# A change to a kernel

A Trainium2 kernel in raw Bass. Each change is traced through the code before it is run; then its result is given, and at the end why.

## The inputs

From the reference program:

~~~python
kernel_name = 'mk_early_fusion_d2_tok_img768_r4_3024fa'
~~~

The reference program's inputs, by name, type and shape:

~~~text
x: float32 [16, 3, 128, 128]
txt: float32 [16, 32, 192]
L0_tok_ln_weight: float32 [3840]
L0_tok_ln_bias: float32 [3840]
L0_tok_proj_weight: float32 [192, 3840]
L0_tok_proj_bias: float32 [192]
L0_attn_W_reduce: float32 [192, 96]
L0_attn_b_reduce: float32 [96]
L0_attn_W_qkv: float32 [96, 288]
L0_attn_b_qkv: float32 [288]
L0_attn_W_proj: float32 [96, 192]
L0_attn_b_proj: float32 [192]
L0_ffn_w_router: float32 [192, 8]
L0_ffn_wi: float32 [8, 192, 768]
L0_ffn_wo: float32 [8, 768, 192]
L1_attn_w_qkv: float32 [576, 192]
L1_attn_w_proj: float32 [192, 192]
L1_attn_b_proj: float32 [192]
L1_ffn_slot_params: float32 [192, 8, 4]
L1_ffn_scale: float32 []
L1_ffn_W_down: float32 [8, 192, 24]
L1_ffn_b_down: float32 [8, 24]
L1_ffn_W_up: float32 [8, 24, 192]
L1_ffn_b_up: float32 [8, 192]
~~~

## The kernel

This version passes the check below. Parts that the changes do not touch are left out, as marked.

~~~python
from contextlib import ExitStack
import concourse.bass as bass
from concourse import mybir
ALU = mybir.AluOpType
ACT = mybir.ActivationFunctionType
F32 = mybir.dt.float32
AX_X = mybir.AxisListType.X
B, C, IMG, PATCH = 16, 3, 128, 16
SIDE = IMG // PATCH
IMG_TOK = SIDE * SIDE
TXT_TOK = 32
N = IMG_TOK + TXT_TOK
D = 192
HD = D // 2
PAIRS = B // 2
# ... lines 16 to 28 left out
E, F = 8, 768
S = 2 * N
CAP = int(2 * 1.25 * S / E)
# ... lines 32 to 34 left out
NS, PS_, HS = 8, 4, 24
NP = NS * PS_
LN_EPS = 1e-5
L1_EPS = 1e-12
L2_EPS = 1e-6
TINY = 1e-18
# ... lines 41 to 47 left out
def build(nc, xin, xhalo, txt, wtok, wtok2, lnw, lnb, tokbias, consts, wred, bred, wqkv0, bqkv0, wproj0, bproj0,
          wrouter, wi, wo, wq1, wkv1, wproj1, bproj1, slots, lscale, wdown, bdown, wup, bup, out):
    with ExitStack() as ctx:
        def sb(name, shape, dt=F32):
            return ctx.enter_context(nc.sbuf_tensor("sb_" + name, shape, dt))
        sems = {}
        def sem(name):
            if name not in sems:
                sems[name] = ctx.enter_context(nc.semaphore(name))
            return sems[name]
        PS = ctx.enter_context(nc.psum_tensor("banks", [128, 8, 512], F32))
# ... lines 59 to 64 left out
        shared = sb("w_tok_e_out", [128, PAIRS * E // 2, D])
# ... lines 66 to 69 left out
        shared2 = sb("tok_xeT", [128, 2 * E * PAIRS * CAP])
        nx = 2 * KT * 128
        x_k = shared2[:, 0:nx].rearrange("k (q t n) -> k q t n", q=2, t=KT)
        x_sq = shared2[:, nx:2 * nx].rearrange("k (q t n) -> k q t n", q=2, t=KT)
        w_eff = shared2[:, 2 * nx:2 * nx + KT * (D + 1)].rearrange("k (t n) -> k t n", t=KT)
# ... lines 75 to 87 left out
        mv = sb("mv", [N, 4, 2])
        rs_tmp = sb("rs_tmp", [128, 8, 4])
        rs = sb("rs", [128, 4])
# ... lines 91 to 117 left out
        xeT = shared2[0:HD].rearrange("k (a e g c) -> k a e g c", a=2, e=E, g=PAIRS)
# ... lines 119 to 121 left out
        e_out = shared[:].rearrange("s (g e) d -> s g e d", g=PAIRS)
# ... lines 123 to 132 left out
        den = sb("den", [HD, 2, 6, 4])
        slot_raw = sb("slot_raw", [HD, 2, NP])
        slot_sq = sb("slot_sq", [HD, 2, NP])
        slot_n = sb("slot_n", [HD, 2, NP])
        slot_s = sb("slot_s", [HD, 6, 2 * PS_])
        l_scale = sb("l_scale", [HD, 1])
        w_down = sb("w_down", [HD, 2, D])
# ... lines 140 to 147 stand in the diff
        dspT = sb("dspT", [128, N])
        d_st = sb("d_st", [128, 3])
        dsp = sb("dsp", [N, 4 * NP])
        x_tT = shared3[:, 0:2 * B * NP].rearrange("k (a s) -> k a s", a=2)
        hidS = shared4[0:HD, 4608:4608 + 2 * B * NP].rearrange("k (a s) -> k a s", a=2)
        y_t = shared2[:, 0:4 * D].rearrange("s (j d) -> s j d", j=4)
        ident = const("ident")
# ... lines 155 to 157 left out
        def flip(dst, src):
            rows = src.shape[0]
            return nc.tensor.transpose(dst, src, ident[0:rows, 0:rows])
        block = ctx.enter_context(nc.Block())
        @block.sync
        def _(sp):
# ... lines 164 to 175 left out
            with sp.Fori(1, PAIRS // 2) as i:
                for q in range(2):
                    sp.wait_ge(sem("tok_ps"), i * 2 + (q - 1))
                    sp.dma_start(x_k[:, q, 0:KT - 1], xin[bass.ds(i * 2 + q, 1)]).then_inc(sem(f"x_in{q}"), 16)
                    sp.dma_start(x_k[0:HALO2, q, KT - 1], xhalo[bass.ds(i * 2 + q, 1)]).then_inc(sem(f"x_in{q}"), 16)
# ... lines 181 to 185 left out
            for dst, src in [(w_q1[:], wq1), (w_kv1[:], wkv1), (w_proj1[:], wproj1),
                             (b_proj1[:], bproj1.partition_broadcast(N)), (slot_raw[:], slots),
                             (l_scale[:], lscale.partition_broadcast(HD)), (w_down[:], wdown), (b_down[:], bdown),
                             (w_up[:], wup), (b_up[:], bup)]:
                sp.dma_start(dst, src).then_inc(sem("layer1_in"), 16)
            with sp.Fori(0, E // 2) as i:
                for q in range(2):
                    sp.wait_ge(sem("eo_ps"), i * 4 + 2 * q + 2)
                    sp.dma_start(wi_sl[:, q], wi[bass.ds(i * 2 + q, 1)]).then_inc(sem(f"wexp_in{q}"), 16)
                    sp.dma_start(wo_sl[:, q], wo[bass.ds(i * 2 + q, 1)]).then_inc(sem(f"wexp_in{q}"), 16)
# ... lines 196 to 201 left out
        def _(gp):
# ... lines 203 to 209 left out
            gp.tensor_copy(w_eff[:, :, D], const("mult")).then_inc(sem("mult_ready"), 1)
            gp.wait_ge(sem("attn0_in"), 16 * 7)
            def keep_normalized(i):
                gp.wait_ge(sem("r_xn"), i * 4 + 4)
                gp.tensor_copy(xn2_all[:, bass.ds(i * 4, 4), :], xnr[:]).then_inc(sem("r_kept"), 1)
            with gp.Fori(0, B // 4) as i:
                gp.wait_ge(sem("a_xn"), i * 4 + 4)
                for p in range(4):
                    hp = h_all[:, bass.ds(i * 4 + (4 + p), 1), :]
                    gp.tensor_tensor(hp, hp, b_proj0[:].unsqueeze(1), ALU.add).then_inc(sem("h_biased"), 1)
                keep_normalized(i)
            keep_normalized(B // 4)
            with gp.Fori(0, PAIRS // 2) as i:
                for q in range(2):
# ... lines 224 to 226 left out
                    gp.tensor_copy(x_disp[:, q], xn2[:, bass.ds(i * 4 + 2 * q, 2), :]).then_inc(sem("xdisp"), 1)
            gp.wait_ge(sem("layer1_in"), 16 * 10)
            gp.wait_ge(sem("xeT"), 2 * PAIRS + 4)
            gp.memset(shared3[:], 0.0).then_inc(sem("pads_zero"), 1)
            with gp.Fori(0, B // 4) as i:
                gp.wait_ge(sem("b_xn"), i * 4 + 4)
                for p in range(4):
                    hp = h[:, bass.ds(i * 4 + p, 1), :]
                    gp.tensor_tensor(hp, hp, b_proj1[:].unsqueeze(1), ALU.add).then_inc(sem("h_biased"), 1)
        @block.tensor
        def _(pe):
            pe.sem_inc(sem("disp_ps"), 4)
            pe.sem_inc(sem("eo_ps"), 4)
            pe.sem_inc(sem("b_h"), 2)
# ... lines 241 to 266 left out
                        mm = nc.tensor.matmul(PS[:, 2 + q, 200:201], x_sq[0:rows, q, t], const("mult")[0:rows, t:t + 1],
                                              start=(t == 0), stop=(t == KT - 1))
# ... lines 269 to 382 left out
            pe.wait_ge(sem("xeT"), 2 * PAIRS + 4)
# ... lines 384 to 406 left out
            pe.wait_ge(sem("layer1_in"), 16 * 10)
            def turn_comb(i):
                for q in range(2):
                    for p in range(2):
                        pe.wait_ge(sem("comb"), i * 4 + 2 * q + p + 1)
                        for ep in range(E // 2):
                            mm = flip(PS[:, 4 * q + p, ep * N:(ep + 1) * N],
                                      comb[:, q, p, 2 * ep:2 * ep + 2].rearrange("t e c -> t (e c)"))
                        mm.then_inc(sem("combT_ps"), 1)
            def combine(i):
                for q in range(2):
                    for p in range(2):
                        pe.wait_ge(sem("combT"), i * 4 + 2 * q + p + 1)
                        for ep in range(E // 2):
                            mm = nc.tensor.matmul(PS[0:N, 4 * q + 2, p * D:(p + 1) * D], combT[:, q, p, ep],
                                                  e_out[:, bass.ds(i * 2 + q, 1), ep].rearrange("s g d -> s (g d)"),
                                                  start=(ep == 0), stop=(ep == E // 2 - 1))
                    mm.then_inc(sem("moe_ps"), 1)
            def linear_inputs(i):
                for q in range(2):
                    pe.wait_ge(sem("b_xn"), i * 4 + 2 * q + 2)
                    for p in range(2):
                        for kh in range(2):
                            mm = flip(PS[0:HD, 4 * q + 3, (kh * 2 + p) * N:(kh * 2 + p + 1) * N],
                                      xn[:, 2 * q + p, kh * HD:(kh + 1) * HD])
                    mm.then_inc(sem("b_xnT_ps"), 1)
                for q in range(2):
                    pe.wait_ge(sem("b_xnT"), i * 2 + q + 1)
                    pe.wait_ge(sem("b_h"), i * 2 + q + 1)
                    for p in range(2):
                        for kh in range(2):
                            mm = nc.tensor.matmul(PS[0:N, 4 * q + p, 0:2 * D], xnT[:, q, kh, p * N:(p + 1) * N],
                                                  w_kv1[:, kh], start=(kh == 0), stop=(kh == 1))
                        mm.then_inc(sem("b_kv_ps"), 1)
                    for mh in range(2):
                        for kh in range(2):
                            mm = nc.tensor.matmul(PS[0:HD, 4 * q + 2, mh * 2 * N:(mh + 1) * 2 * N],
                                                  w_q1[:, kh, mh * HD:(mh + 1) * HD], xnT[:, q, kh],
                                                  start=(kh == 0), stop=(kh == 1))
# ... lines 446 to 477 left out
            LAST = B // 4 - 1
            turn_comb(0)
            combine(0)
            with pe.Fori(0, LAST) as i:
                linear_inputs(i)
                pe.wait_ge(sem("b_kv"), i * 4 + 4)
                pe.wait_ge(sem("b_absk"), i * 4 + 4)
                turn_comb(i + 1)
                keys_values(i)
                pe.wait_ge(sem("b_q1T"), i * 2 + 2)
                combine(i + 1)
                linear_outputs(i)
            linear_inputs(LAST)
# ... lines 491 to 524 stand in the diff
                    mm = nc.tensor.matmul(PS[0:HD, mh], w_down[:, kh, mh * HD:(mh + 1) * HD], x_tT[:, kh],
                                          start=(kh == 0), stop=(kh == 1))
                mm.then_inc(sem("s_hid_ps"), 1)
            pe.wait_ge(sem("s_hidm"), 2)
            for j in range(4):
                if j >= 2:
                    pe.wait_ge(sem("s_yt"), j - 1)
                for mh in range(2):
# ... lines 533 to 535 left out
            for b in range(B):
# ... lines 537 to 540 left out
                rows = slice(p * NP, (p + 1) * NP)
                nc.tensor.matmul(PS[0:N, 4 + b % 4, 0:D], cmbT[rows, j], y_t[rows, j], start=True,
                                 stop=True).then_inc(sem("s_y_ps"), 1)
        @block.scalar
        def _(act):
            def rsqrt_seed(var, tmp, dst, eps, done):
                nc.scalar.activation(tmp, var, ACT.Ln, bias=eps).then_inc(sem("act_ln"), 1)
                act.wait_ge(sem("act_ln"), done)
                return nc.scalar.activation(dst, tmp, ACT.Exp, scale=-0.5)
            act.sem_inc(sem("xeT"), 4)
            act.sem_inc(sem("hidT"), 2)
            eps = eps_col[:, 0:1]
            act.preload_act_table_set("natural_log_exp_and_others")
            act.wait_ge(sem("eps_ready"), 2)
            with act.Fori(0, PAIRS // 2) as i:
                for q in range(2):
# ... lines 557 to 560 left out
                    rsqrt_seed(tok_stat[:, 3:4], tok_stat[:, 4:5], tok_stat[:, 5:6], eps,
                               i * 2 + q + 1).then_inc(sem("tok_seed"), 1)
            LN0 = PAIRS
            act.wait_ge(sem("attn0_in"), 16 * 7)
            act.wait_ge(sem("pads_zero"), 4)
            def norm_seed(i):
                act.wait_ge(sem("a_mv"), i * 4 + 4)
                rsqrt_seed(mv[:, :, 1], rs_tmp[0:N, 0], rs_tmp[0:N, 1], eps[0:N],
                           i * 2 + LN0 + 1).then_inc(sem("a_seed"), 1)
            def route_seed(i):
                act.wait_ge(sem("r_mv"), i * 4 + 4)
                rsqrt_seed(mv[:, :, 1], rs_tmp[0:N, 0], rs_tmp[0:N, 1], eps[0:N],
                           i * 2 + LN0 + 2).then_inc(sem("r_seed"), 1)
            def route_drain(i):
                for q in range(2):
                    act.wait_ge(sem("r_xnT_ps"), i * 2 + q + 1)
                    nc.scalar.copy(xnT[:, q].rearrange("k a t -> k (a t)"), PS[0:HD, 4 * q + 3, 0:4 * N]
                                   ).then_inc(sem("r_xnT"), 1)
                for q in range(2):
                    act.wait_ge(sem("r_logit_ps"), i * 2 + q + 1)
                    nc.scalar.copy(logits_all[:, bass.ds(i * 4 + 2 * q, 2), :],
# ... lines 582 to 584 left out
            with act.Fori(0, B // 4) as i:
                for q in range(2):
                    act.wait_ge(sem("a_xnT_ps"), i * 2 + q + 1)
                    nc.scalar.copy(xnT[:, q].rearrange("k a t -> k (a t)"), PS[0:HD, 4 * q, 0:4 * N]).then_inc(sem("a_xnT"), 1)
                route_seed(i)
                for q in range(2):
                    act.wait_ge(sem("a_xr_ps"), i * 2 + q + 1)
                    nc.scalar.activation(xrT[:, q], PS[0:C1, 4 * q + 1, 0:2 * N], ACT.Identity, bias=b_red[:]
                                         ).then_inc(sem("a_xrT"), 1)
                    nc.scalar.activation(xr_rep[:, q], PS[0:C1, 4 * q + 1, 0:2 * N].rearrange("c (a t) -> c a t", t=SEG)
                                         .unsqueeze(2).to_broadcast([C1, 2 * SEGS, GRP, SEG]), ACT.Identity, bias=b_red[:]
                                         ).then_inc(sem("a_xrT"), 1)
                for q in range(2):
                    act.wait_ge(sem("a_kexp"), i * 2 + q + 1)
                    nc.scalar.activation(qT[:, q, :, :, 0:SEG],
                                         PS[0:C1, 4 * q, 0:2 * N].rearrange("c (p s t) -> c p s t", p=2, s=SEGS),
                                         ACT.Identity, bias=b_qkv0[:, 0:1]).then_inc(sem("a_qT"), 1)
                for q in range(2):
                    act.wait_ge(sem("a_sub"), i * 2 + q + 1)
                    nc.scalar.activation(prob[:, q], prob[:, q], ACT.Exp, scale=SCALE0).then_inc(sem("a_exp"), 1)
                route_drain(i)
                norm_seed(i + 1)
                for q in range(2):
                    for p in range(2):
                        act.wait_ge(sem("a_probT_ps"), i * 4 + 2 * q + p + 1)
                        nc.scalar.copy(probT[:, q, p].rearrange("k g t -> k (g t)"),
                                       PS[0:GRP * SEG, 4 * q + (0 if p else 3), 0:NGRP * 128]).then_inc(sem("a_probT"), 1)
                for q in range(2):
                    act.wait_ge(sem("a_oT_ps"), i * 2 + q + 1)
                    nc.scalar.activation(oT[:, q], PS[0:C1, 4 * q + 1, 0:2 * N], ACT.Identity, bias=b_qkv0[:, 2:3]
# ... lines 615 to 621 stand in the diff
                for q in range(2):
                    for dh in range(2):
                        act.wait_ge(sem("disp_ps"), i * 4 + 2 * q + dh + 5)
# ... lines 625 to 630 stand in the diff
                        act.wait_ge(sem("hid_ps"), i * 2 * FT + q * FT + f + 1)
                        if f == 0:
                            act.wait_ge(sem("eo_ps"), i * 4 + 2 * q + 2)
                        nc.scalar.activation(hidT[:, q, f], PS[:, f % 2, 0:SLOTS], ACT.Relu).then_inc(sem("hidT"), 1)
            def drain_comb(i):
                for q in range(2):
                    for p in range(2):
                        act.wait_ge(sem("combT_ps"), i * 4 + 2 * q + p + 1)
                        nc.scalar.copy(combT[:, q, p].rearrange("s e t -> s (e t)"), PS[:, 4 * q + p, 0:E // 2 * N]
                                       ).then_inc(sem("combT"), 1)
            def linear_seed(i):
                act.wait_ge(sem("b_mv"), i * 4 + 4)
                rsqrt_seed(mv[:, :, 1], rs_tmp[0:N, 0], rs_tmp[0:N, 1], eps[0:N], i + LN1 + 1).then_inc(sem("b_seed"), 1)
            def drain_inputs(i):
                for q in range(2):
# ... lines 646 to 651 stand in the diff
                        nc.scalar.activation(abs_k[:, q, p], PS[0:N, 4 * q + p, 0:D], ACT.Abs).then_inc(sem("b_absk"), 1)
                    act.wait_ge(sem("b_q_ps"), i * 2 + q + 1)
                    nc.scalar.copy(q1T[:, q].rearrange("k a t -> k (a t)"), PS[0:HD, 4 * q + 2, 0:4 * N]).then_inc(sem("b_q1T"), 1)
            def drain_outputs(i):
                for q in range(2):
# ... lines 657 to 696 stand in the diff
        @block.vector
        def _(ve):
            def refine(var, eps, seed, t, dst, base, per, i, k):
                def tick(ins, j):
                    ins.then_inc(sem("dve_newton"), 1)
                    ve.wait_ge(sem("dve_newton"), i * (4 * per) + (base + 4 * k + j))
                tick(ve.scalar_tensor_tensor(t[0], var, eps, seed, ALU.add, ALU.mult), 1)
                tick(ve.tensor_tensor(t[1], t[0], seed, ALU.mult), 2)
                tick(ve.tensor_scalar(t[2], t[1], -0.5, 1.5, ALU.mult, ALU.add), 3)
                tick(ve.tensor_tensor(dst, t[2], seed, ALU.mult), 4)
            ve.sem_inc(sem("e_out"), 4)
            ve.memset(eps_col[:, 0:1], LN_EPS).then_inc(sem("eps_ready"), 1)
# ... lines 709 to 712 left out
            for t in range(KT - 1):
                shifts = range(5 * t, 5 * t + 5) if t < KT_IN else range(5 * t, 5 * t + 1)
                for k in shifts:
# ... lines 716 to 718 left out
                    if k == shifts[0]:
                        ins = ve.tensor_scalar(dst, w_tok[:, k], ln_w[:, k:k + 1], None, ALU.mult)
                    else:
                        ve.wait_ge(sem("fold"), n)
                        ins = ve.scalar_tensor_tensor(dst, w_tok[:, k], ln_w[:, k:k + 1], dst, ALU.mult, ALU.add)
                    if k == shifts[-1]:
                        ins.then_inc(sem("w_eff"), 1)
                    else:
                        ins.then_inc(sem("fold"), 1)
                        n += 1
            ve.wait_ge(sem("wtok2_in"), 16)
            ve.tensor_scalar(w_eff[0:HALO2, KT - 1, 0:D], w_tok2[:], ln_w[0:HALO2, W_TILES:W_TILES + 1], None,
                             ALU.mult).then_inc(sem("w_eff"), 1)
            ve.wait_ge(sem("bias_row_ps"), 1)
            ve.wait_ge(sem("tokbias_in"), 16)
            ve.tensor_tensor(bias_row[:], PS[:, 0, 0:D], tok_bias[:], ALU.add).then_inc(sem("bias_row"), 1)
# ... lines 735 to 739 left out
            with ve.Fori(0, PAIRS // 2) as i:
                for q in range(2):
                    ps = PS[:, 2 + q]
                    ve.wait_ge(sem("tok_ps"), i * 2 + q + 1)
                    ve.tensor_scalar(st[:, 0:1], ps[:, D:D + 1], -1.0 / PATCH_DIM, None, ALU.mult).then_inc(sem("tok_m"), 1)
                    ve.tensor_scalar(st[:, 1:2], ps[:, 200:201], 1.0 / PATCH_DIM, None, ALU.mult).then_inc(sem("tok_m"), 1)
                    ve.wait_ge(sem("tok_m"), i * 6 + q * 3 + 2)
                    ve.tensor_tensor(st[:, 2:3], st[:, 0:1], st[:, 0:1], ALU.mult).then_inc(sem("tok_m"), 1)
                    ve.wait_ge(sem("tok_m"), i * 6 + q * 3 + 3)
                    ve.tensor_tensor(st[:, 3:4], st[:, 1:2], st[:, 2:3], ALU.subtract).then_inc(sem("tok_var"), 1)
                    ve.scalar_tensor_tensor(tok_mid[:], col_sum[:], st[:, 0:1], ps[:, 0:D], ALU.mult, ALU.add
                                            ).then_inc(sem("tok_mid"), 1)
                    ve.wait_ge(sem("tok_seed"), i * 2 + q + 1)
                    refine(st[:, 3:4], LN_EPS, st[:, 5:6], [st[:, 6:7], st[:, 7:8], st[:, 8:9]], st[:, 9:10], 0, 2, i, q)
                    ve.wait_ge(sem("tok_mid"), i * 2 + q + 3)
                    for p in range(2):
                        rows = slice(p * IMG_TOK, (p + 1) * IMG_TOK)
                        ve.scalar_tensor_tensor(h[0:IMG_TOK, bass.ds(i * 4 + 2 * q + p, 1), :].rearrange("t b d -> t (b d)"),
                                                tok_mid[rows], st[rows, 9:10], bias_row[rows], ALU.mult, ALU.add
                                                ).then_inc(sem("h_tok"), 1)
            NW0 = 4 * PAIRS
            def moments(i, np_, name, base, per, at=4):
                stand(ve)
                for p in range(np_):
                    ve.bn_stats(stat6[:, p], h_all[:, bass.ds(i * np_ + (at + p), 1), :].rearrange("t b d -> t (b d)")
                                ).then_inc(sem("stat6"), 1)
                for p in range(np_):
                    ve.wait_ge(sem("stat6"), i * per + (base + p + 1))
                    stand(ve)
                    ve.bn_aggr(mv[:, p], stat6[:, p]).then_inc(sem(name + "_mv"), 1)
            def normalize(i, np_, name, dst, scale, at=4):
                for p in range(np_):
                    ve.tensor_scalar(dst[:, p], h_all[:, bass.ds(i * np_ + (at + p), 1), :].rearrange("t b d -> t (b d)"),
                                     mv[:, p, 0:1], scale[0:N, p:p + 1], ALU.subtract, ALU.mult).then_inc(sem(name), 1)
            tmp4 = [rs_tmp[0:N, 2], rs_tmp[0:N, 3], rs_tmp[0:N, 4]]
# ... lines 775 to 777 left out
            hm = const("headmask", C1).unsqueeze(2).to_broadcast([C1, GRP, 2 * N])
            vm = const("vmask", GRP * SEG)
            every_key = [128, NGRP, 2 * GRP, SEG]
            def norm_rest(i):
                ve.wait_ge(sem("a_seed"), i + 1)
                refine(mv[:, :, 1], LN_EPS, rs_tmp[0:N, 1], tmp4, rs[0:N], NW0, 2, i, 0)
                normalize(i, 4, "a_xn", xn, rs)
            def route_norm(i):
                moments(i, 4, "r", 4, 8, at=0)
                ve.wait_ge(sem("r_seed"), i + 1)
                refine(mv[:, :, 1], LN_EPS, rs_tmp[0:N, 1], tmp4, rs[0:N], NW0, 2, i, 1)
                normalize(i, 4, "r_xn", xnr, rs, at=0)
            ve.wait_ge(sem("pads_zero"), 4)
            moments(0, 4, "a", 0, 8)
            norm_rest(0)
            with ve.Fori(0, B // 4) as i:
                route_norm(i)
                for q in range(2):
                    ve.wait_ge(sem("a_qk_ps"), i * 2 + q + 1)
                    ve.scalar_tensor_tensor(k_exp[:, q], PS[0:C1, 4 * q, 2 * N:4 * N].unsqueeze(1).to_broadcast([C1, GRP, 2 * N]),
                                            b_qkv0[:, 1:2], hm, ALU.add, ALU.mult).then_inc(sem("a_kexp"), 1)
                for q in range(2):
                    for p in range(2):
                        ve.wait_ge(sem("a_v_ps"), i * 4 + 2 * q + p + 1)
                        ve.tensor_tensor(v_exp[:, q, p].rearrange("k s (g c) -> k (s g) c", g=NGRP),
                                         PS[0:GRP * SEG, 4 * q + 2 + p, 0:SEGS * C1].rearrange("k (a c) -> k a c", c=32),
                                         vm.unsqueeze(1).to_broadcast([GRP * SEG, SEGS * NGRP, 32]), ALU.mult
                                         ).then_inc(sem("a_vexp"), 1)
                for q in range(2):
# ... lines 807 to 809 left out
                    ve.tensor_reduce(smax[:, q], s_ps, AX_X, ALU.max).then_inc(sem("a_max"), 1)
                    ve.wait_ge(sem("a_max"), i * 2 + q + 1)
                    ve.tensor_tensor(pr, s_ps, smax[:, q].unsqueeze(3).to_broadcast(every_key), ALU.subtract
                                     ).then_inc(sem("a_sub"), 1)
                moments(i + 1, 4, "a", 0, 8)
                for q in range(2):
                    pr = prob[:, q].rearrange("q g p (h k) -> q g (p h) k", k=SEG)
                    ve.wait_ge(sem("a_exp"), i * 2 + q + 1)
                    ve.tensor_reduce(ssum[:, q], pr, AX_X, ALU.add).then_inc(sem("a_sum"), 1)
                    ve.wait_ge(sem("a_sum"), i * 4 + 2 * q + 1)
                    ve.reciprocal(ssum[:, q], ssum[:, q]).then_inc(sem("a_sum"), 1)
                    ve.wait_ge(sem("a_sum"), i * 4 + 2 * q + 2)
                    ve.tensor_tensor(pr, pr, ssum[:, q].unsqueeze(3).to_broadcast(every_key), ALU.mult
# ... lines 823 to 825 left out
                for q in range(2):
                    ve.wait_ge(sem("a_proj_ps"), i * 2 + q + 1)
                    ve.wait_ge(sem("h_biased"), i * 4 + 4)
                    hp = h[:, bass.ds(i * 4 + 2 * q, 2), :]
                    ve.tensor_tensor(hp, hp, PS[0:N, 4 * q + 2, 0:2 * D].rearrange("t (p d) -> t p d", p=2), ALU.add
                                     ).then_inc(sem("a_h"), 1)
                ve.wait_ge(sem("r_kept"), i + 1)
# ... lines 833 to 839 stand in the diff
            def then(ins):
                step[0] += 1
                ins.then_inc(sem("r_step"), 1)
                ve.wait_ge(sem("r_step"), step[0])
            rev = const("rev", N).unsqueeze(1).to_broadcast([N, B, E])
            ve.wait_ge(sem("r_logit"), PAIRS + 2)
            then(ve.tensor_reduce(r_top[:, 0], logits[:], AX_X, ALU.max))
            ve.tensor_tensor(r_e[:, 0], logits[:], wide(r_top[:, 0]), ALU.subtract).then_inc(sem("r_shift"), 1)
            def pick(src, best, tmp, dst):
                then(ve.tensor_tensor(tmp, src, wide(best), ALU.is_equal))
                then(ve.tensor_tensor(tmp, tmp, rev, ALU.mult))
                then(ve.tensor_reduce(r_top[:, 1], tmp, AX_X, ALU.max))
                return ve.tensor_tensor(dst, tmp, wide(r_top[:, 1]), ALU.is_equal)
            then(pick(logits[:], r_top[:, 0], r_e[:, 5], r_e[:, 2]))
            then(ve.scalar_tensor_tensor(r_e[:, 3], r_e[:, 2], -3e38, logits[:], ALU.mult, ALU.add))
            then(ve.tensor_reduce(r_top[:, 2], r_e[:, 3], AX_X, ALU.max))
# ... lines 856 to 858 left out
            then(ve.tensor_reduce(r_top[:, 3], r_e[:, 1], AX_X, ALU.add))
            then(ve.reciprocal(r_top[:, 4], r_top[:, 3]))
            then(ve.tensor_tensor(r_e[:, 0], r_e[:, 1], wide(r_top[:, 4]), ALU.mult))
            then(ve.tensor_tensor(r_e[:, 5], r_e[:, 2], r_e[:, 4], ALU.add))
            then(ve.tensor_tensor(gate_of[:], r_e[:, 0], r_e[:, 5], ALU.mult))
            ve.wait_ge(sem("r_count_ps"), 1)
            count = PS[0:N, 3, 0:4 * PAIRS * E].rearrange("t (k p g e) -> t k g p e", k=2, p=2, g=PAIRS)
            four = lambda x: x.rearrange("t (g p) e -> t g p e", p=2)
            then(ve.tensor_tensor(four(r_e[:, 0]), four(r_e[:, 2]), count[:, 0], ALU.mult))
            then(ve.tensor_tensor(four(r_e[:, 1]), four(r_e[:, 4]), count[:, 1], ALU.mult))
            then(ve.scalar_tensor_tensor(slot_of[:], r_e[:, 0], -1.0, r_e[:, 1], ALU.add, ALU.add))
            iota = const("iota", N).unsqueeze(1).to_broadcast([N, E, CAP])
            def place(b):
                return slot_of[:, bass.ds(b, 1), :].rearrange("t b e -> t (b e)").unsqueeze(2).to_broadcast([N, E, CAP])
            with ve.Fori(0, PAIRS // 2) as i:
                for q in range(2):
                    ve.wait_ge(sem("disp_ps"), i * 4 + 2 * q + 2)
# ... lines 876 to 881 stand in the diff
                    for half in range(2):
                        ve.wait_ge(sem("eo_ps"), i * 4 + 2 * q + half + 5)
                        for z in range(2):
                            ve.tensor_copy(
                                e_out[64 * q:64 * q + CAP, half * 4 + z:half * 4 + z + 3:2, bass.ds(i, 1)].rearrange("s g e d -> s g (e d)"),
                                PS[64 * z:64 * z + CAP, 2 + half, 0:2 * D].rearrange("s (g d) -> s g d", g=2)
                            ).then_inc(sem("e_out"), 1)
            ve.wait_ge(sem("layer1_in"), 16 * 10)
            l1m = const("l1mask", HD)
            ve.wait_ge(sem("pads_zero"), 5)
            def build_comb(i):
                for q in range(2):
                    for p in range(2):
# ... lines 895 to 898 left out
                        g = gate_of[:, bass.ds(b, 1), :].rearrange("t b e -> t (b e)").unsqueeze(2).to_broadcast([N, E, CAP])
                        ve.tensor_tensor(cm, cm, g, ALU.mult).then_inc(sem("comb"), 1)
            def add_combined(i):
                for q in range(2):
                    ve.wait_ge(sem("moe_ps"), i * 2 + q + 1)
                    hp = h[:, bass.ds(i * 4 + 2 * q, 2), :]
                    ve.tensor_tensor(hp, hp, PS[0:N, 4 * q + 2, 0:2 * D].rearrange("t (p d) -> t p d", p=2), ALU.add
                                     ).then_inc(sem("moe_h"), 1)
                ve.wait_ge(sem("moe_h"), i * 2 + 2)
                moments(i, 4, "b", 2 * B + 8, 4)
                ve.wait_ge(sem("b_seed"), i + 1)
                refine(mv[:, :, 1], LN_EPS, rs_tmp[0:N, 1], tmp4, rs[0:N], NW1, 1, i, 0)
                normalize(i, 4, "b_xn", xn, rs)
            def linear_middle(i):
# ... lines 913 to 916 left out
                for q in range(2):
# ... lines 918 to 920 left out
                    for mh in range(2):
                        ve.tensor_reduce(dn[:, 0].rearrange("k (p a) -> k a p", a=2)[:, mh],
                                         q1T[:, q, mh].rearrange("k (p t) -> k p t", p=2), AX_X, ALU.add,
# ... lines 924 to 930 left out
                    ve.reciprocal(dn[:, 3:5], dn[:, 1:3]).then_inc(sem("b_den"), 1)
                    ve.wait_ge(sem("b_den"), c + 5)
                    ve.tensor_tensor(dn[:, 5], dn[:, 3], dn[:, 4], ALU.mult).then_inc(sem("b_den"), 1)
                    ve.wait_ge(sem("b_den"), c + 6)
                    for p in range(2):
                        for mh in range(2):
                            j = p * 2 + mh
                            ve.scalar_tensor_tensor(kv_bd[:, q, p, mh], PS[0:HD, 4 * q + 3, j * HD:(j + 1) * HD],
                                                    dn[:, 5, j:j + 1], l1m, ALU.mult, ALU.mult).then_inc(sem("b_kvbd"), 1)
            def add_projected(i):
                for q in range(2):
                    ve.wait_ge(sem("b_proj_ps"), i * 2 + q + 1)
                    ve.wait_ge(sem("h_biased"), i * 4 + (B + 4))
# ... lines 944 to 950 stand in the diff
                ve.wait_ge(sem("combT_ps"), i * 4 + 4)
                build_comb(i + 1)
# ... lines 953 to 1022 stand in the diff
                m = upm[:, mh * NS:(mh + 1) * NS].unsqueeze(2).to_broadcast([HD, NS, PS_]).unsqueeze(1)
                hv = hidS[:, mh].rearrange("k (b n s) -> k b n s", b=B, n=NS)
                for n in range(NS):
                    hn = hv[:, :, n]
                    ins = ve.tensor_scalar(hn, hn, upm[:, mh * NS + n:mh * NS + n + 1], None, ALU.mult)
                ins.then_inc(sem("s_hidm"), 1)
            for j in range(4):
                ve.wait_ge(sem("s_yt_ps"), j + 1)
                ve.tensor_tensor(y_t[:, j], PS[:, 2 + j % 2, 0:D], b_up[:], ALU.add).then_inc(sem("s_yt"), 1)
            for b in range(B):
                ve.wait_ge(sem("s_y_ps"), b + 1)
                ve.tensor_tensor(h[:, b], h[:, b], PS[0:N, 4 + b % 4, 0:D], ALU.add).then_inc(sem("y_added"), 1)
def constants():
# ... lines 1036 to 1044 left out
    c["upmask"] = np.concatenate([(r[:HD, None] // HS + mh * 4 == r[None, :NS]) for mh in range(2)], axis=1)
# ... lines 1046 to 1052 left out
    c["mult"] = m.T
# ... lines 1054 to 1061 left out
def kernel(**inputs):
# ... lines 1063 to 1074 left out
    xin = allk[:(KT - 1) * 128].reshape(KT - 1, 128, PAIRS, 128).transpose(2, 1, 0, 3)
    xhalo = allk[(KT - 1) * 128:].reshape(HALO2, PAIRS, 128).transpose(1, 0, 2)
# ... lines 1077 to 1122 left out
~~~

## The check

Each version is built for the chip and then run in the instruction-level simulator with its race detector on. The run must end, and the outputs must be finite and agree with the reference within bounds. A version can fail by a data race, a semaphore race, a deadlock, NaN or inf, wrong values, a read of memory that it has not written, or a refusal by the build. The simulator fills memory that was never written with NaN and refuses most reads of bytes that still belong to an earlier tile.

## Change 1, to the kernel above

~~~diff
--- before.py
+++ after.py
@@ -140,8 +140,9 @@
         b_down = sb("b_down", [HD, 2])
         w_up = sb("w_up", [HD, 2, D])
         b_up = sb("b_up", [128, D])
-        xs = shared2[0:N, 768:1536].rearrange("t (p d) -> t p d", p=4)
-        xsT = shared2[0:HD, 1536:1536 + 8 * N].rearrange("k (a t) -> k a t", a=2)
+        xs = shared2[0:N, 4 * D:20 * D].rearrange("t (r p d) -> t r p d", r=4, p=4)
+        xsT = shared2[0:HD, 20 * D:20 * D + 8 * N].rearrange("k (a t) -> k a t", a=2)
+        soft_st = sb("soft_rows_stat", [N, 12, 4])
         cmb = sb("cmb", [N, 4, NP])
         c_st = sb("c_st", [N, 3, 4])
         cmbT = sb("cmbT", [128, 4, N])
@@ -491,34 +492,49 @@
             keys_values(LAST)
             linear_outputs(LAST)
             pe.wait_ge(sem("slot_n"), 2)
-            with pe.Fori(0, 4) as i:
+            def soft_logits(j):
+                if j > 0:
+                    pe.wait_ge(sem("s_xsT"), 2 * j)
                 for p in range(4):
-                    pe.wait_ge(sem("s_xs"), i * 4 + p + 1)
+                    pe.wait_ge(sem("s_xs"), j * 4 + p + 1)
                     for kh in range(2):
-                        mm = flip(PS[0:HD, kh, p * N:(p + 1) * N], xs[:, p, kh * HD:(kh + 1) * HD])
+                        mm = flip(PS[0:HD, 2 + kh, p * N:(p + 1) * N], xs[:, j, p, kh * HD:(kh + 1) * HD])
                 mm.then_inc(sem("s_xsT_ps"), 1)
-                pe.wait_ge(sem("s_xsT"), i * 2 + 2)
+                pe.wait_ge(sem("s_xsT"), j * 2 + 2)
+                if j > 0:
+                    pe.wait_ge(sem("s_csub"), j)
+                    pe.wait_ge(sem("s_dexp"), j)
                 for p in range(4):
                     for kh in range(2):
-                        mm = nc.tensor.matmul(PS[0:N, 2, p * NP:(p + 1) * NP], xsT[:, kh, p * N:(p + 1) * N], slot_n[:, kh],
+                        mm = nc.tensor.matmul(PS[0:N, 0, p * NP:(p + 1) * NP], xsT[:, kh, p * N:(p + 1) * N], slot_n[:, kh],
                                               start=(kh == 0), stop=(kh == 1))
                 mm.then_inc(sem("s_log_ps"), 1)
                 for kh in range(2):
                     for p in range(4):
-                        mm = nc.tensor.matmul(PS[p * NP:(p + 1) * NP, 3, 0:N], slot_n[:, kh], xsT[:, kh, p * N:(p + 1) * N],
+                        mm = nc.tensor.matmul(PS[p * NP:(p + 1) * NP, 4, 0:N], slot_n[:, kh], xsT[:, kh, p * N:(p + 1) * N],
                                               start=(kh == 0), stop=(kh == 1), skip_group_check=True)
                 mm.then_inc(sem("s_logT_ps"), 1)
-                pe.wait_ge(sem("s_dspT"), i + 1)
-                flip(PS[0:N, 4, 0:128], dspT[:]).then_inc(sem("s_dsp_ps"), 1)
-                pe.wait_ge(sem("s_cmb"), i + 1)
-                flip(PS[:, 5, 0:N], cmb[:].rearrange("t p n -> t (p n)")).then_inc(sem("s_cmbT_ps"), 1)
-                pe.wait_ge(sem("s_dsp"), i + 1)
+            def soft_inputs(j):
+                pe.wait_ge(sem("s_dspT"), j + 1)
+                flip(PS[0:N, 5, 0:128], dspT[:]).then_inc(sem("s_dsp_ps"), 1)
+                pe.wait_ge(sem("s_cmb"), j + 1)
+                if j > 0:
+                    pe.wait_ge(sem("s_cmbT"), j)
+                flip(PS[:, 6, 0:N], cmb[:].rearrange("t p n -> t (p n)")).then_inc(sem("s_cmbT_ps"), 1)
+                pe.wait_ge(sem("s_dsp"), j + 1)
+                if j > 0:
+                    pe.wait_ge(sem("s_xtT"), j)
                 for p in range(4):
                     for dh in range(2):
-                        mm = nc.tensor.matmul(PS[0:HD, 6, dh * 128 + p * NP:dh * 128 + (p + 1) * NP],
-                                              xs[:, p, dh * HD:(dh + 1) * HD], dsp[:, p * NP:(p + 1) * NP],
+                        mm = nc.tensor.matmul(PS[0:HD, 7, dh * 128 + p * NP:dh * 128 + (p + 1) * NP],
+                                              xs[:, j, p, dh * HD:(dh + 1) * HD], dsp[:, p * NP:(p + 1) * NP],
                                               start=True, stop=True)
                 mm.then_inc(sem("s_xt_ps"), 1)
+            soft_logits(0)
+            for j in range(4):
+                if j < 3:
+                    soft_logits(j + 1)
+                soft_inputs(j)
             pe.wait_ge(sem("s_xtT"), 4)
             for mh in range(2):
                 for kh in range(2):
@@ -615,7 +631,7 @@
                                          ).then_inc(sem("a_oT"), 1)
             route_seed(B // 4)
             route_drain(B // 4)
-            LN1 = LN0 + 2 * (B // 4) + 2
+            LN1 = LN0 + 2 * (B // 4) + 3
             act.wait_ge(sem("r_shift"), 1)
             nc.scalar.activation(r_e[:, 1], r_e[:, 0], ACT.Exp).then_inc(sem("r_exp"), 1)
             with act.Fori(0, PAIRS // 2) as i:
@@ -625,6 +641,8 @@
                         nc.scalar.copy(xeT[:, dh, :, bass.ds(i * 2 + q, 1)].rearrange("k e g c -> k e (g c)"),
                                        PS[0:HD, 4 + 2 * q + dh, 0:E * CAP].rearrange("k (e c) -> k e c", e=E)
                                        ).then_inc(sem("xeT"), 1)
+            act.wait_ge(sem("slot_ss"), 1)
+            rsqrt_seed(slot_s[:, 0], slot_s[:, 1], slot_s[:, 2], 0.0, LN1).then_inc(sem("slot_seed"), 1)
             with act.Fori(0, E // 2) as i:
                 for q in range(2):
                     for f in range(FT):
@@ -646,6 +664,7 @@
                     act.wait_ge(sem("b_xnT_ps"), i * 2 + q + 1)
                     nc.scalar.copy(xnT[:, q].rearrange("k a t -> k (a t)"), PS[0:HD, 4 * q + 3, 0:4 * N]
                                    ).then_inc(sem("b_xnT"), 1)
+            def drain_keys(i):
                 for q in range(2):
                     for p in range(2):
                         act.wait_ge(sem("b_kv"), i * 4 + 2 * q + p + 1)
@@ -657,40 +676,50 @@
                     act.wait_ge(sem("b_oT_ps"), i * 2 + q + 1)
                     nc.scalar.copy(o1T[:, q].rearrange("k p a t -> k (p a t)"), PS[0:HD, 4 * q, 0:4 * N]
                                    ).then_inc(sem("b_o1T"), 1)
+            def soft_seed(j):
+                act.wait_ge(sem("s_var"), 2 * j + 2)
+                rsqrt_seed(soft_st[:, 0:2], soft_st[:, 2:4], soft_st[:, 4:6], 0.0, LN2 + j + 1).then_inc(sem("s_seed"), 1)
+            def soft_drain(j):
+                act.wait_ge(sem("s_dsp_ps"), j + 1)
+                if j > 0:
+                    act.wait_ge(sem("s_xt_ps"), j)
+                nc.scalar.copy(dsp[:], PS[0:N, 5, 0:128]).then_inc(sem("s_dsp"), 1)
+                act.wait_ge(sem("s_cmbT_ps"), j + 1)
+                nc.scalar.copy(cmbT[:, j], PS[:, 6, 0:N]).then_inc(sem("s_cmbT"), 1)
+                act.wait_ge(sem("s_xt_ps"), j + 1)
+                nc.scalar.copy(x_tT[:, :, j * 128:(j + 1) * 128], PS[0:HD, 7, 0:256].rearrange("k (a s) -> k a s", a=2)
+                               ).then_inc(sem("s_xtT"), 1)
             LAST = B // 4 - 1
+            LN2 = LN1 + B // 4
             drain_comb(0)
             linear_seed(0)
             with act.Fori(0, LAST) as i:
                 drain_inputs(i)
+                drain_keys(i)
                 drain_comb(i + 1)
                 drain_outputs(i)
                 linear_seed(i + 1)
             drain_inputs(LAST)
+            soft_seed(0)
+            drain_keys(LAST)
             drain_outputs(LAST)
-            LN2 = LN1 + B // 4
-            act.wait_ge(sem("slot_ss"), 1)
-            rsqrt_seed(slot_s[:, 0], slot_s[:, 1], slot_s[:, 2], 0.0, LN2 + 1).then_inc(sem("slot_seed"), 1)
-            LN3 = LN2 + 1
-            with act.Fori(0, 4) as i:
-                act.wait_ge(sem("s_mv"), i * 4 + 4)
-                rsqrt_seed(mv[:, :, 1], rs_tmp[0:N, 0], rs_tmp[0:N, 1], eps[0:N], i * 2 + LN3 + 1).then_inc(sem("s_seed"), 1)
-                act.wait_ge(sem("s_varmax"), i + 1)
-                rsqrt_seed(rs_tmp[0:N, 5], rs_tmp[0:N, 6], rs_tmp[0:N, 7], 0.0, i * 2 + LN3 + 2).then_inc(sem("s_seed"), 1)
-                act.wait_ge(sem("s_xsT_ps"), i + 1)
+            soft_seed(1)
+            for j in range(4):
+                act.wait_ge(sem("s_xsT_ps"), j + 1)
                 for kh in range(2):
-                    nc.scalar.copy(xsT[:, kh], PS[0:HD, kh, 0:4 * N]).then_inc(sem("s_xsT"), 1)
-                act.wait_ge(sem("s_dmax"), i + 1)
-                nc.scalar.activation(dspT[:], PS[:, 3, 0:N], ACT.Exp, bias=d_st[:, 0:1],
+                    nc.scalar.copy(xsT[:, kh], PS[0:HD, 2 + kh, 0:4 * N]).then_inc(sem("s_xsT"), 1)
+                if j > 0:
+                    soft_drain(j - 1)
+                act.wait_ge(sem("s_dmax"), j + 1)
+                if j > 0:
+                    act.wait_ge(sem("s_dsp_ps"), j)
+                nc.scalar.activation(dspT[:], PS[:, 4, 0:N], ACT.Exp, bias=d_st[:, 0:1],
                                      accum_out=d_st[:, 1:2]).then_inc(sem("s_dexp"), 1)
-                act.wait_ge(sem("s_csub"), i + 1)
+                act.wait_ge(sem("s_csub"), j + 1)
                 nc.scalar.activation(cmb[:], cmb[:], ACT.Exp).then_inc(sem("s_cexp"), 1)
-                act.wait_ge(sem("s_dsp_ps"), i + 1)
-                nc.scalar.copy(dsp[:], PS[0:N, 4, 0:128]).then_inc(sem("s_dsp"), 1)
-                act.wait_ge(sem("s_cmbT_ps"), i + 1)
-                nc.scalar.copy(cmbT[:, bass.ds(i, 1), :], PS[:, 5:6, 0:N]).then_inc(sem("s_cmbT"), 1)
-                act.wait_ge(sem("s_xt_ps"), i + 1)
-                nc.scalar.copy(x_tT[:, :, bass.ds(i * 128, 128)], PS[0:HD, 6, 0:256].rearrange("k (a s) -> k a s", a=2)
-                               ).then_inc(sem("s_xtT"), 1)
+                if j < 2:
+                    soft_seed(j + 2)
+            soft_drain(3)
             for mh in range(2):
                 act.wait_ge(sem("s_hid_ps"), mh + 1)
                 nc.scalar.activation(hidS[:, mh], PS[0:HD, mh], ACT.Gelu, bias=b_down[:, mh:mh + 1]).then_inc(sem("s_gelu"), 1)
@@ -833,7 +862,7 @@
                 ve.wait_ge(sem("r_xnT_ps"), i * 2 + 2)
                 ve.wait_ge(sem("a_h"), i * 2 + 2)
             route_norm(B // 4)
-            NW1 = NW0 + 8 * (B // 4) + 8
+            NW1 = NW0 + 8 * (B // 4) + 12
             def wide(x):
                 return x.unsqueeze(2).to_broadcast([N, B, E])
             step = [0]
@@ -876,6 +905,28 @@
                     for p in range(2):
                         ve.tensor_tensor(onehot[:, q, p].rearrange("t (e c) -> t e c", e=E), iota,
                                          place(i * 4 + (2 * q + p)), ALU.is_equal).then_inc(sem("onehot"), 1)
+            ve.wait_ge(sem("layer1_in"), 16 * 10)
+            ve.tensor_tensor(slot_sq[:], slot_raw[:], slot_raw[:], ALU.mult).then_inc(sem("slot_step"), 1)
+            ve.wait_ge(sem("slot_step"), 1)
+            ve.tensor_reduce(slot_s[:, 3].rearrange("k (a s) -> k a s", a=2),
+                             slot_sq[:].rearrange("k a (n s) -> k a s n", n=NS), AX_X, ALU.add).then_inc(sem("slot_step"), 1)
+            ve.wait_ge(sem("slot_step"), 2)
+            ve.tensor_scalar(slot_s[:, 0], slot_s[:, 3], TINY, None, ALU.max).then_inc(sem("slot_ss"), 1)
+            ve.wait_ge(sem("slot_seed"), 1)
+            refine(slot_s[:, 0], 0.0, slot_s[:, 2], [slot_s[:, 4], slot_s[:, 5], slot_s[:, 1]], slot_s[:, 4], NW1 - 4, 0, 0, 0)
+            ve.tensor_tensor(slot_s[:, 5], slot_s[:, 3], slot_s[:, 4], ALU.mult).then_inc(sem("slot_step"), 1)
+            ve.wait_ge(sem("slot_step"), 3)
+            ve.tensor_scalar(slot_s[:, 1], slot_s[:, 5], L2_EPS, None, ALU.add).then_inc(sem("slot_step"), 1)
+            ve.wait_ge(sem("slot_step"), 4)
+            ve.reciprocal(slot_s[:, 2], slot_s[:, 1]).then_inc(sem("slot_step"), 1)
+            ve.wait_ge(sem("slot_step"), 5)
+            ve.tensor_scalar(slot_s[:, 5], slot_s[:, 2], l_scale[:], None, ALU.mult).then_inc(sem("slot_step"), 1)
+            ve.wait_ge(sem("slot_step"), 6)
+            for a in range(2):
+                ve.tensor_tensor(slot_n[:, a].rearrange("k (n s) -> k n s", n=NS),
+                                 slot_raw[:, a].rearrange("k (n s) -> k n s", n=NS),
+                                 slot_s[:, 5, a * PS_:(a + 1) * PS_].unsqueeze(1).to_broadcast([HD, NS, PS_]), ALU.mult
+                                 ).then_inc(sem("slot_n"), 1)
             ve.wait_ge(sem("pads_zero"), 4)
             with ve.Fori(0, E // 2) as i:
                 for q in range(2):
@@ -944,7 +995,49 @@
                     hp = h[:, bass.ds(i * 4 + 2 * q, 2), :]
                     ve.tensor_tensor(hp, hp, PS[0:N, 4 * q + 1, 0:2 * D].rearrange("t (p d) -> t p d", p=2), ALU.add
                                      ).then_inc(sem("b_h"), 1)
+            def soft_rows(j):
+                ve.wait_ge(sem("b_h"), 2 * j + 4)
+                moments(j, 4, "s", 3 * B + 8, 4)
+                ve.wait_ge(sem("s_mv"), j * 4 + 4)
+                ve.tensor_scalar(soft_st[:, 0], mv[:, :, 1], LN_EPS, None, ALU.add).then_inc(sem("s_var"), 1)
+                ve.tensor_scalar(soft_st[:, 1], mv[:, :, 1], TINY, None, ALU.max).then_inc(sem("s_var"), 1)
+                ve.wait_ge(sem("s_var"), 2 * j + 2)
+                ve.wait_ge(sem("s_seed"), j + 1)
+                refine(soft_st[:, 0:2], 0.0, soft_st[:, 4:6],
+                       [soft_st[:, 6:8], soft_st[:, 8:10], soft_st[:, 10:12]], soft_st[:, 2:4], NW2, 1, j, 0)
+                def tick(ins, k):
+                    ins.then_inc(sem("s_scale"), 1)
+                    ve.wait_ge(sem("s_scale"), j * 5 + k)
+                tick(ve.tensor_tensor(soft_st[:, 6], mv[:, :, 1], soft_st[:, 3], ALU.mult), 1)
+                tick(ve.scalar_tensor_tensor(soft_st[:, 7], soft_st[:, 6], float(D) ** 0.5, soft_st[:, 2], ALU.mult, ALU.mult), 2)
+                tick(ve.tensor_scalar(soft_st[:, 8], soft_st[:, 7], L2_EPS, None, ALU.add), 3)
+                tick(ve.reciprocal(soft_st[:, 9], soft_st[:, 8]), 4)
+                tick(ve.tensor_tensor(soft_st[:, 10], soft_st[:, 9], soft_st[:, 2], ALU.mult), 5)
+                normalize(j, 4, "s_xs", xs[:, j], soft_st[:, 10])
+            def soft_weights(j):
+                log = PS[0:N, 0, 0:4 * NP].rearrange("t (p n) -> t p n", p=4)
+                ve.wait_ge(sem("s_log_ps"), j + 1)
+                ve.tensor_reduce(c_st[:, 0], log, AX_X, ALU.max).then_inc(sem("s_soft"), 1)
+                ve.wait_ge(sem("s_soft"), j * 4 + 1)
+                if j > 0:
+                    ve.wait_ge(sem("s_cmbT_ps"), j)
+                ve.tensor_tensor(cmb[:], log, c_st[:, 0].unsqueeze(2).to_broadcast([N, 4, NP]), ALU.subtract
+                                 ).then_inc(sem("s_csub"), 1)
+                ve.wait_ge(sem("s_logT_ps"), j + 1)
+                ve.tensor_reduce(d_st[:, 0:1], PS[:, 4, 0:N], AX_X, ALU.max, negate=True).then_inc(sem("s_dmax"), 1)
+                ve.wait_ge(sem("s_dexp"), j + 1)
+                ve.reciprocal(d_st[:, 2:3], d_st[:, 1:2]).then_inc(sem("s_soft"), 1)
+                ve.wait_ge(sem("s_soft"), j * 4 + 2)
+                ve.tensor_scalar(dspT[:], dspT[:], d_st[:, 2:3], None, ALU.mult).then_inc(sem("s_dspT"), 1)
+                ve.wait_ge(sem("s_cexp"), j + 1)
+                ve.tensor_reduce(c_st[:, 1], cmb[:], AX_X, ALU.add).then_inc(sem("s_soft"), 1)
+                ve.wait_ge(sem("s_soft"), j * 4 + 3)
+                ve.reciprocal(c_st[:, 2], c_st[:, 1]).then_inc(sem("s_soft"), 1)
+                ve.wait_ge(sem("s_soft"), j * 4 + 4)
+                ve.tensor_tensor(cmb[:], cmb[:], c_st[:, 2].unsqueeze(2).to_broadcast([N, 4, NP]), ALU.mult
+                                 ).then_inc(sem("s_cmb"), 1)
             LAST = B // 4 - 1
+            NW2 = NW1 + 4 * (B // 4)
             build_comb(0)
             add_combined(0)
             with ve.Fori(0, LAST) as i:
@@ -953,70 +1046,15 @@
                 linear_middle(i)
                 add_combined(i + 1)
                 add_projected(i)
+            soft_rows(0)
             linear_middle(LAST)
+            soft_rows(1)
             add_projected(LAST)
-            NW2 = NW1 + 4 * (B // 4)
-            ve.tensor_tensor(slot_sq[:], slot_raw[:], slot_raw[:], ALU.mult).then_inc(sem("slot_step"), 1)
-            ve.wait_ge(sem("slot_step"), 1)
-            ve.tensor_reduce(slot_s[:, 3].rearrange("k (a s) -> k a s", a=2),
-                             slot_sq[:].rearrange("k a (n s) -> k a s n", n=NS), AX_X, ALU.add).then_inc(sem("slot_step"), 1)
-            ve.wait_ge(sem("slot_step"), 2)
-            ve.tensor_scalar(slot_s[:, 0], slot_s[:, 3], TINY, None, ALU.max).then_inc(sem("slot_ss"), 1)
-            ve.wait_ge(sem("slot_seed"), 1)
-            refine(slot_s[:, 0], 0.0, slot_s[:, 2], [slot_s[:, 4], slot_s[:, 5], slot_s[:, 1]], slot_s[:, 4], NW2, 0, 0, 0)
-            NW3 = NW2 + 4
-            ve.tensor_tensor(slot_s[:, 5], slot_s[:, 3], slot_s[:, 4], ALU.mult).then_inc(sem("slot_step"), 1)
-            ve.wait_ge(sem("slot_step"), 3)
-            ve.tensor_scalar(slot_s[:, 1], slot_s[:, 5], L2_EPS, None, ALU.add).then_inc(sem("slot_step"), 1)
-            ve.wait_ge(sem("slot_step"), 4)
-            ve.reciprocal(slot_s[:, 2], slot_s[:, 1]).then_inc(sem("slot_step"), 1)
-            ve.wait_ge(sem("slot_step"), 5)
-            ve.tensor_scalar(slot_s[:, 5], slot_s[:, 2], l_scale[:], None, ALU.mult).then_inc(sem("slot_step"), 1)
-            ve.wait_ge(sem("slot_step"), 6)
-            for a in range(2):
-                ve.tensor_tensor(slot_n[:, a].rearrange("k (n s) -> k n s", n=NS),
-                                 slot_raw[:, a].rearrange("k (n s) -> k n s", n=NS),
-                                 slot_s[:, 5, a * PS_:(a + 1) * PS_].unsqueeze(1).to_broadcast([HD, NS, PS_]), ALU.mult
-                                 ).then_inc(sem("slot_n"), 1)
-            ve.wait_ge(sem("b_h"), PAIRS + 2)
-            tmp4 = [rs_tmp[0:N, 2], rs_tmp[0:N, 3], rs_tmp[0:N, 4]]
-            with ve.Fori(0, 4) as i:
-                moments(i, 4, "s", 3 * B + 8, 4)
-                ve.wait_ge(sem("s_mv"), i * 4 + 4)
-                ve.tensor_scalar(rs_tmp[0:N, 5], mv[:, :, 1], TINY, None, ALU.max).then_inc(sem("s_varmax"), 1)
-                ve.wait_ge(sem("s_varmax"), i + 1)
-                ve.wait_ge(sem("s_seed"), i * 2 + 2)
-                refine(mv[:, :, 1], LN_EPS, rs_tmp[0:N, 1], tmp4, rs[0:N], NW3, 2, i, 0)
-                refine(rs_tmp[0:N, 5], 0.0, rs_tmp[0:N, 7], tmp4, rs_tmp[0:N, 6], NW3, 2, i, 1)
-                def tick(ins, j):
-                    ins.then_inc(sem("s_scale"), 1)
-                    ve.wait_ge(sem("s_scale"), i * 5 + j)
-                tick(ve.tensor_tensor(rs_tmp[0:N, 2], mv[:, :, 1], rs_tmp[0:N, 6], ALU.mult), 1)
-                tick(ve.scalar_tensor_tensor(rs_tmp[0:N, 3], rs_tmp[0:N, 2], float(D) ** 0.5, rs[0:N], ALU.mult, ALU.mult), 2)
-                tick(ve.tensor_scalar(rs_tmp[0:N, 4], rs_tmp[0:N, 3], L2_EPS, None, ALU.add), 3)
-                tick(ve.reciprocal(rs_tmp[0:N, 2], rs_tmp[0:N, 4]), 4)
-                tick(ve.tensor_tensor(rs_tmp[0:N, 3], rs_tmp[0:N, 2], rs[0:N], ALU.mult), 5)
-                normalize(i, 4, "s_xs", xs, rs_tmp[:, 3])
-                log = PS[0:N, 2, 0:4 * NP].rearrange("t (p n) -> t p n", p=4)
-                ve.wait_ge(sem("s_log_ps"), i + 1)
-                ve.tensor_reduce(c_st[:, 0], log, AX_X, ALU.max).then_inc(sem("s_soft"), 1)
-                ve.wait_ge(sem("s_soft"), i * 4 + 1)
-                ve.tensor_tensor(cmb[:], log, c_st[:, 0].unsqueeze(2).to_broadcast([N, 4, NP]), ALU.subtract
-                                 ).then_inc(sem("s_csub"), 1)
-                ve.wait_ge(sem("s_logT_ps"), i + 1)
-                ve.tensor_reduce(d_st[:, 0:1], PS[:, 3, 0:N], AX_X, ALU.max, negate=True).then_inc(sem("s_dmax"), 1)
-                ve.wait_ge(sem("s_dexp"), i + 1)
-                ve.reciprocal(d_st[:, 2:3], d_st[:, 1:2]).then_inc(sem("s_soft"), 1)
-                ve.wait_ge(sem("s_soft"), i * 4 + 2)
-                ve.tensor_scalar(dspT[:], dspT[:], d_st[:, 2:3], None, ALU.mult).then_inc(sem("s_dspT"), 1)
-                ve.wait_ge(sem("s_cexp"), i + 1)
-                ve.tensor_reduce(c_st[:, 1], cmb[:], AX_X, ALU.add).then_inc(sem("s_soft"), 1)
-                ve.wait_ge(sem("s_soft"), i * 4 + 3)
-                ve.reciprocal(c_st[:, 2], c_st[:, 1]).then_inc(sem("s_soft"), 1)
-                ve.wait_ge(sem("s_soft"), i * 4 + 4)
-                ve.tensor_tensor(cmb[:], cmb[:], c_st[:, 2].unsqueeze(2).to_broadcast([N, 4, NP]), ALU.mult
-                                 ).then_inc(sem("s_cmb"), 1)
-                ve.wait_ge(sem("s_xt_ps"), i + 1)
+            soft_rows(2)
+            soft_weights(0)
+            soft_rows(3)
+            for j in range(1, 4):
+                soft_weights(j)
             upm = const("upmask", HD)
             for mh in range(2):
                 ve.wait_ge(sem("s_gelu"), mh + 1)
~~~

### Trace

1. Inventory, in diff order.
 - Buffers: `xs` becomes four blocks at `shared2` columns 768..3839, `xsT` moves to 3840..4607, and `soft_st` [96,12,4] is new.
 - PE: the `Fori` becomes `soft_logits`/`soft_inputs` in Python. Flips go to banks 2 and 3, logits to banks 0 and 4, transposes to 5 and 6, x_t to 7.
 - ACT: `LN1` grows by one. The slot seed moves ahead of the expert loop. `drain_inputs` is split, giving `drain_keys`. `soft_seed` and `soft_drain` are new, and the final loop is rewritten.
 - DVE: `NW1` grows by four. The slot normalisation moves ahead of the expert loop. `soft_rows` and `soft_weights` are new and interleaved with the layer tail.

2. Buffer bounds. CAP = int(2·1.25·192/8) = 60, so `shared2` has 2·8·8·60 = 7680 columns. `xs` ends at 3840, `xsT` at 3840 + 768 = 4608, and `y_t` keeps 0..767. They are mutually disjoint. The known older tenant `xeT` is read by the expert matmuls, and DVE waits for `eo_ps` to drain those before any `soft_rows`. Whether a left-out view such as `combT` lies in columns 2304..4607 is not visible.

3. Does `act_ln` still count? Tokens give 8. Five norm seeds and five route seeds bring it to 18. `LN1` = 8 + 8 + 3 = 19 is the slot seed's own target. `linear_seed(i)` then targets 20..23, `LN2` = 23, and `soft_seed(j)` targets 24..27. Each is exactly one increment above the last, in ACT's program order.

4. Does `dve_newton` count? `NW0` = 32, ten refines bring it to 72, and the slot refine has base `NW1 - 4` = 32+32+12-4 = 72 and ends at 76. Four linear refines reach 92 = `NW2`, and soft refine j waits on 92+4j+1..4. `stat6` is 40 after the a and r moments and 56 after b. The soft base is 3·16+8 = 56, and `add_combined(3)` precedes `soft_rows(0)`. All agree.

5. Early slot block: can `ve.wait_ge(sem("layer1_in"), 16 * 10)` hang before the expert loop? SP issues those ten loads before the expert-weight loop, so no expert result can be needed for them. ACT reaches `slot_ss` after its `xeT` copies, which need the one-hots DVE has already produced. DVE then waits for `slot_seed`, which ACT supplies before its first hidT. That circle does not close on itself.

6. Operands and values of `soft_st`. Rows 0:2 hold var+eps and max(var,TINY), and the seed lands in 4:6. The Newton temporaries are 6:12 and the result is 2:4. Row 3 times var gives the standard deviation, and row 2 is the layer-norm scale. Row 10, a [96,4] slice, is handed to `normalize`. All rows are written before use. All are fp32 SBUF operands starting at partition 0. ACT rewrites 2:4 for block j+1 only after `s_var` ≥ 2j+4, which DVE raises after its reads for block j.

7. Does `soft_rows(j)` read finished rows? `b_h` starts at 2 and each `add_projected(i)` adds 2. The wait `2 * j + 4` therefore means block j is projected: 4 for j=0, 6 for j=1, 8 for j=2, 10 for j=3. At `soft_rows(0)` the loop has done blocks 0..2 (value 8). `soft_rows(3)` follows `add_projected(LAST)`.

8. `soft_rows(0)` in front of `linear_middle(LAST)`. ACT order is `drain_inputs(LAST)`, `soft_seed(0)`, `drain_keys(LAST)`. `drain_inputs(3)` needs `b_xnT_ps` from PE, which needs `b_xn` ≥ 16 from `add_combined(3)`, already issued by DVE. ACT then reaches `act.wait_ge(sem("s_var"), 2)`, DVE has raised it, and `s_seed` becomes 1. DVE's wait `j + 1` = 1 passes.

9. `soft_rows(1)`. DVE has done `linear_middle(3)`, so PE can run the visible path to `b_oT_ps` and ACT gets through `drain_outputs(LAST)`. Then `soft_seed(1)` waits for `s_var` ≥ 4, raised by DVE, and sets `s_seed` to 2. DVE waits for 2 and passes. `add_projected(LAST)` follows, needing only PE's projection and the Pool bias adds, and `b_h` becomes 10.

10. PSUM during this stretch. PE runs `soft_logits(0)` with `s_xs` = 4 and writes banks 2 and 3. `add_projected(LAST)` reads banks 1 and 5 (`4 * q + 1`), which `soft_logits(0)` does not touch; it uses 2, 3, 0 and 4. Banks 0 and 4 held oT, copied by ACT before its first soft copies, and PE waits for `s_xsT` ≥ 2 before writing those two. No collision is printed here. The reads that last used banks 2 and 3 are gated in left-out PE lines.

11. `soft_rows(2)`: who provides the third seed? DVE issues, after `add_projected(LAST)`:
 `soft_rows(2)` / `soft_weights(0)` / `soft_rows(3)`.
 Inside `soft_rows(2)`, `s_var` rises to 6, then `ve.wait_ge(sem("s_seed"), j + 1)` asks for 3. ACT's value is 2 after `soft_seed(1)`. The third increment is `soft_seed(2)`, which stands in the final ACT loop at j=0, behind `if j < 2: soft_seed(j + 2)`, at the end of the body.

12. The ACT body for j=0, in order: `s_xsT_ps` ≥ 1 (PE gives it), two `xsT` copies, then `act.wait_ge(sem("s_dmax"), 1)`. The only printed increment of `s_dmax` is in `soft_weights`: `ve.tensor_reduce(d_st[:, 0:1], PS[:, 4, 0:N], ..., negate=True).then_inc(sem("s_dmax"), 1)`. `soft_weights(0)` comes after `soft_rows(2)` on DVE. So DVE waits for `s_seed` = 3, held back by ACT waiting for `s_dmax` = 1, held back by DVE. `act.wait_ge(sem("s_csub"), 1)` would block it for the same reason.

13. Could anything else lift either semaphore? The initial `sem_inc` calls printed name `disp_ps`, `eo_ps`, `b_h`, `xeT`, `hidT` and `e_out`, not these two. The removed code gave two `s_seed` per trip against waits of `i * 2 + 2`, so a hidden prefill would have let DVE read an unfinished seed. PE cannot break the circle. After `soft_logits(0)` it enters `soft_logits(1)`, flips block 1, and waits for `s_xsT` ≥ 4. ACT makes that copy only at j=1. All three queues stop. ACT and VectorE queues are strict FIFO (the Trainium skill, "TensorE: Matmul & The Clock Gate"), so `soft_weights(0)` cannot overtake the blocked wait.

14. Remaining places, briefly. `soft_drain(j - 1)` at j≥1 waits for `s_dsp_ps`, which PE gives once `s_dspT` is up. Bank 7 reuse waits on `s_xtT`. `cmb` reuse waits on `s_cmbT_ps`. These guards look complete but lie beyond the blocked point.

15. Weighing. The circle `s_seed` 3 → `s_dmax` 1 → `soft_weights(0)` behind `soft_rows(2)` does not depend on timing and holds on every schedule. The only competitor met earlier would be an unseen alias in `shared2` under the early `xs` writes, which no printed line supports. The forecast is a hang in the soft-routing tail, with VectorE, ScalarE and then TensorE stopped.

Verdict before the run: it deadlocks (chance of passing: 3 in 100).

### Result

The version deadlocked.

~~~text
DeadlockException: Deadlock detected!
simulate(): machine quiescent with 27 timeline(s) still parked — deadlock:
  core 0 I-1312: parked on SemWait { wait: SyncWait { sync_type: semaphore, id: 180, ant_name: Some("s_xsT"), wait_mode: sem_ge_imm, wait_value: Some(4), wait_reg: None }, receive_overhead_ns: 12 }
  core 0 I-149: parked on SemWait { wait: SyncWait { sync_type: semaphore, id: 116, ant_name: Some("y_added"), wait_mode: sem_ge_imm, wait_value: Some(4), wait_reg: None }, receive_overhead_ns: 0 }
  core 0 I-1898: parked on SemWait { wait: SyncWait { sync_type: semaphore, id: 216, ant_name: Some("s_dmax"), wait_mode: sem_ge_imm, wait_value: Some(1), wait_reg: None }, receive_overhead_ns: 8 }
  core 0 I-3128: parked on SemWait { wait: SyncWait { sync_type: semaphore, id: 215, ant_name: Some("s_seed"), wait_mode: sem_ge_imm, wait_value: Some(3), wait_reg: None }, receive_overhead_ns: 7 }
[cut]
~~~

## Trying a fix

Steps 11 and 12 found this fault. The printed part of the message, cut afterwards, has `s_seed` parked at 3, `s_dmax` at 1 and PE's `s_xsT` at 4. `soft_seed(2)` must precede the soft loop, and `soft_seed(3)` has the same slip: it must follow block 0's exponentials.

~~~diff
--- before.py
+++ after.py
@@ -705,4 +705,5 @@
             drain_outputs(LAST)
             soft_seed(1)
+            soft_seed(2)
             for j in range(4):
                 act.wait_ge(sem("s_xsT_ps"), j + 1)
@@ -718,6 +719,6 @@
                 act.wait_ge(sem("s_csub"), j + 1)
                 nc.scalar.activation(cmb[:], cmb[:], ACT.Exp).then_inc(sem("s_cexp"), 1)
-                if j < 2:
-                    soft_seed(j + 2)
+                if j == 0:
+                    soft_seed(3)
             soft_drain(3)
             for mh in range(2):
~~~

`soft_seed(2)` needs only `s_var` 6, which VectorE raises after `add_projected(LAST)`. The exponentials of block 0 then release `soft_weights(0)`, and `soft_rows(3)` raises `s_var` to 8 for the fourth seed before VectorE needs `s_dmax` served at 2. Seed order and the `act_ln` targets 24 to 27 stay. The risk is an unseen alias under the larger `xs` and `xsT`, or a race in the tail that the hang hid; the printed guards look complete. Chance of passing: 82 in 100.

The patched version passed the check.

The run confirms that the patched version passes with both seed moves together; neither hunk was run alone, nor was the version run on a chip. The patch cures the fault and keeps the row and weight order on VectorE. It gives up some overlap: the `xsT` copies of block 1 now queue behind `soft_seed(3)`, and those of block 0 behind `soft_seed(2)`. That call could also stand just after those copies, ahead of the `s_dmax` wait, so the statement above that it must precede the soft loop is stricter than the code requires.

## Why change 1 failed

The rule comes from the code, and the first run confirms it: an increment behind a wait on one in-order queue cannot release the queue that must satisfy that wait, if that queue's satisfying increment stands behind the wait to be released. In the kernel before the change, ACT issued both seeds of a trip ahead of `s_dmax`, and DVE took them before its weights.

A chip would hang too (not run): the Trainium skill's page "TensorE: Matmul & The Clock Gate" gives ACT and DVE strict FIFO queues.

The trace in hindsight. The forecast before the first run was right. Steps 11 and 12 decided it, and step 13 placed TensorE's stop. The counts hold on recounting: `LN1` 19, `LN2` 23, `NW1` 76, `NW2` 92, the soft `stat6` base 56, and `xsT` ending at 4608.

Step 2 (other views in `shared2`) and step 10 (last readers of banks 2 and 3) rested on left-out lines. The patched version keeps both layouts and passes, which settles them for the simulator under that order. Step 14's guards lay past the blocked point in the failing run and are passed in the patched version. The trace missed a second circle of the same kind. `soft_seed(3)`, at the end of ACT's body for j=1, stands behind the wait for `s_dmax` 2, which `soft_weights(1)` raises only after `soft_rows(3)` has its fourth seed. This is read from the code: the first run stopped before it, and the second hunk removed it.

To carry over. When software pipelining moves a producer's next stage ahead of the current stage's consumer work on one queue, list both queues in issue order for the first trips, and check that each prefetched reply (here `soft_seed(2)`) is issued before the partner queue waits on the work now placed behind it.
